# A change to a kernel

A Trainium2 kernel in raw Bass for eight cores. Each change is traced through the code before it is run; then its result is given, and at the end why.

## The inputs

From the reference program:

~~~python
kernel_name = 'mk_flamingo_gated_d1_seqx_r4_6cda47'
~~~

The reference program's inputs, by name, type and shape, before any split over the cores:

~~~text
x: float32 [16, 256, 512]
ctx_2048: float32 [16, 256, 512]
g_xattn: float32 [1]
g_ffn: float32 [1]
L0_xattn_time_decay: float32 [512]
L0_xattn_time_first: float32 [512]
L0_ffn_gate_w: float32 [8, 512]
L0_ffn_wd: float32 [8, 128, 512]
L0_ffn_bd: float32 [8, 128]
L0_ffn_wu: float32 [8, 512, 128]
L0_ffn_bu: float32 [8, 512]
L0_ffn_ws_d: float32 [128, 512]
L0_ffn_bs_d: float32 [128]
L0_ffn_ws_u: float32 [512, 128]
L0_ffn_bs_u: float32 [512]
~~~

## The kernel

This version passes the check below. Parts that the changes do not touch are left out, as marked.

~~~python
import numpy as np
import concourse.bass as bass
from concourse import mybir
from contextlib import ExitStack
B, T, C = 16, 256, 512
NE, BOT = 8, 128
P = 128
CORES = 8
ROWS = B * T // CORES
NT = ROWS // P
TILES_PER_SEQ = T // P
NC = C // P
NH = NE + 1
NG, PER_G = 3, 3
GROUP_H = PER_G * BOT
GROUP = [NE + GROUP_H, GROUP_H, GROUP_H]
GROUP_AT = [0, NC * GROUP[0], NC * (GROUP[0] + GROUP[1])]
WD_COLS = NC * sum(GROUP)
SLOT = P + 1
KB = 64
SPLIT_UP = 3
EPS = 1e-5
O_ID = 0
O_TD = O_ID + P
O_TF = O_TD + NC
O_GX = O_TF + NC
O_IOTA = O_GX + 2
N_SMALL = O_IOTA + NE
def build(nc, x, ctx, smalls, bias_up, bias_down, w_down, w_up, out):
    F32, F32R, U32 = mybir.dt.float32, mybir.dt.float32r, mybir.dt.uint32
    ACT = mybir.ActivationFunctionType
    ALU = mybir.AluOpType
    EXP_TANH, LN_EXP, GELU_TANH = "exp_and_others", "natural_log_exp_and_others", "gelu_and_others"
# ... lines 34 to 37 left out
    with stack:
        def sb(name, shape, dt=F32):
            return stack.enter_context(nc.sbuf_tensor(name, shape, dt))
        def ps(name, shape):
            return stack.enter_context(nc.psum_tensor(name, shape, F32))
        def sem(name):
            return stack.enter_context(nc.semaphore(name))
# ... lines 45 to 50 left out
        bu_raw = sb("bu_raw", [KB, C])
        bu = sb("bu", [P, C], F32R)
        bd_raw = sb("bd_raw", [NH, BOT])
        bd_hi, bd_lo = sb("bd_hi", [NH, BOT], F32R), sb("bd_lo", [NH, BOT], F32R)
        bd = sb("bd", [P, sum(GROUP)], F32R)
        pm = sb("pm", [P, P], F32R)
        sm = sb("sm", [P, N_SMALL])
# ... lines 58 to 66 left out
        act_h = sb("act_h", [P, NG, PER_G, BOT])
# ... lines 68 to 71 left out
        rate, decay = sb("rate", [P, NC]), sb("decay", [P, NC])
        s_old, s_new = sb("s_old", [P, NC]), sb("s_new", [P, NC])
        th2, tg = sb("th2", [P, 2]), sb("tg", [P, 2])
# ... lines 75 to 83 left out
        share = sb("share", [P, NT, NH])
# ... lines 85 to 94 left out
        def wd_pair(w, g, half):
            at, n = GROUP_AT[g] + 2 * half * GROUP[g], 2 * GROUP[g]
            return w[:, at:at + n]
# ... lines 98 to 100 left out
        HALVES, WHOLE = [(0, 2), (2, NC)], [(0, NC)]
        PARTS = [HALVES] + [WHOLE] * (NT - 1)
        CUTS = [HALVES] * NT
# ... lines 104 to 106 left out
        def parts_to(t, part=-1):
            return count_to(PARTS, t, part)
        def cuts_to(t, part=-1):
# ... lines 110 to 112 left out
        small_in, bu_in, bd_in = sem("small_in"), sem("bu_in"), sem("bd_in")
# ... lines 114 to 122 left out
        bu_zero, bu_hi_done, bu_done = sem("bu_zero"), sem("bu_hi_done"), sem("bu_done")
        bd_zero, bd_hi_done, bd_lo_done, bd_done = sem("bd_zero"), sem("bd_hi_done"), sem("bd_lo_done"), sem("bd_done")
        pm_done, comb_zero, parts_zero = sem("pm_done"), sem("comb_zero"), sem("parts_zero")
        u_split, tanh_done, tg_done = sem("u_split"), sem("tanh_done"), sem("tg_done")
        decay_step, scales_done, decay_row_done = sem("decay_step"), sem("scales_done"), sem("decay_row_done")
# ... lines 128 to 132 left out
        pv_done, pT_done = sem("pv_done"), sem("pT_done")
        sc_done, carry_done, scan_done, nd_done = sem("sc_done"), sem("carry_done"), sem("scan_done"), sem("nd_done")
        ln_done, r0_done, dr_done, r1_done = sem("ln_done"), sem("r0_done"), sem("dr_done"), sem("r1_done")
        y_done, yT_done, x1_done = sem("y_done"), sem("yT_done"), sem("x1_done")
        bn2_done, mv2_done, ve2_done = sem("bn2_done"), sem("mv2_done"), sem("ve2_done")
        rs2_done = sem("rs2_done")
        norm_done, normT_done = sem("norm_done"), sem("normT_done")
        n_hi_done, n_lo_done = sem("n_hi_done"), sem("n_lo_done")
        down_done, gate_step, th_done = sem("down_done"), sem("gate_step"), sem("th_done")
        parts_step, combT_sb = sem("parts_step"), sem("combT_sb")
        gelu_done, scale_done, hT_done = sem("gelu_done"), sem("scale_done"), sem("hT_done")
        h_out_done, h_lo_done = sem("h_out_done"), sem("h_lo_done")
        up_done, fin_done = sem("up_done"), sem("fin_done")
        GS = 8
        block = stack.enter_context(nc.Block())
        @block.sync
        def _(sp):
            def load_x(t):
                sp.dma_start(xs[:, t, :], x_d[t]).then_inc(x_in[t], 16)
            def load_ctx(t):
                sp.dma_start(cv[:, t, :], ctx_d[t]).then_inc(ctx_in[t], 16)
            def load_down(g):
                at = slice(GROUP_AT[g], GROUP_AT[g] + NC * GROUP[g])
                sp.dma_start(wd_raw[:, at], w_down[:, at]).then_inc(wd_in[g], 16)
            def load_up(g):
                at = slice(PER_G * g, PER_G * (g + 1))
                sp.dma_start(wu_raw[:, at, :].rearrange("p n c -> p (n c)"),
                             w_up[:, PER_G * g * C:PER_G * (g + 1) * C]).then_inc(wu_in[g], 16)
            load_x(0)
            sp.dma_start(sm[:, :], smalls).then_inc(small_in, 16)
            load_ctx(0)
            load_x(1)
            load_ctx(1)
            sp.dma_start(bd_raw[:, :], bias_down).then_inc(bd_in, 16)
            load_down(0)
            sp.dma_start(bu_raw[:, :], bias_up).then_inc(bu_in, 16)
            load_down(2)
            load_x(2)
            load_down(1)
            load_ctx(2)
            load_up(0)
            load_up(1)
            sp.wait_ge(down_done, NG)
            load_up(2)
            load_x(3)
            load_ctx(3)
            for t in range(NT):
                sp.wait_ge(fin_done, t + 1)
                sp.dma_start(out_d[t], xs[:, t, :]).then_inc(out_done[t], 16)
            for t in range(NT):
                sp.wait_ge(out_done[t], 16)
        @block.tensor
        def _(pe):
            def keep_warm(n):
                for _ in range(n):
                    nc.tensor.matmul(up_ps[:, 0:P], ident, ident, start=True, stop=True)
            def front_part(t, half, k):
                src = (cv, pk)[k]
                for c in (2 * half, 2 * half + 1):
                    last = nc.tensor.transpose(front_ps[:, c, k, :], src[:, t, c * P:(c + 1) * P], ident)
                return last
            def transpose_first():
                for half in range(2):
                    pe.wait_ge(p_done, half + 1)
                    front_part(0, half, 1)
                for half in range(2):
                    pe.wait_ge(pv_done, half + 1)
                    front_part(0, half, 0).then_inc(pT_done, 1)
            def transpose_front(t, half):
                pe.wait_ge(nd_done, NC * (t - 1) + 2 * half + 2)
                pe.wait_ge(pv_done, parts_to(t))
                front_part(t, half, 1)
                front_part(t, half, 0).then_inc(pT_done, 1)
            def transpose_y(t):
                if t >= 1:
                    pe.wait_ge(gelu_done, NG * (t - 1) + 2)
                for part, (a, b) in enumerate(CUTS[t]):
                    pe.wait_ge(y_done, cuts_to(t, part))
                    for c in range(a, b):
                        last = nc.tensor.transpose(down_ps[:, 1, c * P:(c + 1) * P], nd[:, t % 2, c, 0, 0:P], ident)
                last.then_inc(yT_done, 1)
            def transpose_normed(t):
                pe.wait_ge(norm_done, t + 1)
                if t >= 1:
                    pe.wait_ge(gelu_done, NG * (t - 1) + 3)
                for c in range(NC):
                    last = nc.tensor.transpose(down_ps[:, 2, c * P:(c + 1) * P], normed[:, c * P:(c + 1) * P], ident)
                last.then_inc(normT_done, 1)
            def add_bias(g):
                nc.tensor.matmul(down_ps[:, g, 0:GROUP[g]], pm[:, :], group_bias(g), start=False, stop=True) \
                    .then_inc(down_done, 1)
            def down_high(t, g):
                acc = down_ps[:, g, 0:GROUP[g]]
                if t >= 1:
                    pe.wait_ge(gelu_done, NG * (t - 1) + g + 1)
                if g == 0 and t >= 1:
                    pe.wait_ge(gate_step, GS * (t - 1) + 1)
                if g == 1:
                    pe.wait_ge(x1_done, t + 1)
                if g == 2:
                    pe.wait_ge(n_lo_done, t + 1)
                if t == 0:
                    pe.wait_ge(wd_hi_done[g], 2)
                for c in range(NC):
                    pe.wait_ge(n_hi_done, parts_to(t, c // 2 if len(PARTS[t]) > 1 else 0))
                    nc.tensor.matmul(acc, n_hi[:, c, :], wd_at(wd_hi, g, c), start=(c == 0), stop=False)
            def down_low(t, g):
                acc = down_ps[:, g, 0:GROUP[g]]
                pe.wait_ge(n_lo_done, t + 1)
# ... lines 242 to 251 left out
                if t == 0 and g == 0:
                    pe.wait_ge(bd_done, 32)
                    pe.wait_ge(pm_done, 2)
                add_bias(g)
            def transpose_h(t, g):
                j = NG * t + g
                pe.wait_ge(scale_done, j + 1)
                if j >= 2:
                    pe.wait_ge(h_out_done, j - 1)
                    if (j - 2) // NG >= SPLIT_UP:
                        pe.wait_ge(h_lo_done, low_to((j - 2) // NG, (j - 2) % NG))
                for i in range(PER_G):
                    last = nc.tensor.transpose(hT_ps[:, j % 2, i * P:(i + 1) * P], act_h[:, g, i, :], ident)
                last.then_inc(hT_done, 1)
            def transpose_shares(t):
                pe.wait_ge(parts_step, 2 * t + 2)
                pe.wait_ge(h_out_done, NG * t + 1)
                if t >= SPLIT_UP:
                    pe.wait_ge(h_lo_done, low_to(t, 0))
                nc.tensor.transpose(hT_ps[0:KB, t % 2, GROUP_H:GROUP_H + P],
                                    parts[:, t, :, :].rearrange("p k e -> p (k e)").bitcast(F32),
                                    ident)
            def add_shares(t):
                pe.wait_ge(combT_sb, t + 1)
                if t == 0:
                    pe.wait_ge(bu_done, 1)
                nc.tensor.matmul(up_ps[:, :], combT[:, :], bu[:, :], start=False, stop=False)
            def up_plain(t, i):
                g = i // PER_G
                pe.wait_ge(h_out_done, NG * t + g + 1)
                if i == 0 and t >= 1:
                    pe.wait_ge(fin_done, t)
                if t == 0:
                    pe.wait_ge(wu_in[g], 16)
                if i == NH - 1:
                    add_shares(t)
                mm = nc.tensor.matmul(up_ps[:, :], h_all[:, i, :], wu_raw[:, i, :], start=(i == 0), stop=(i == NH - 1))
                if i % PER_G == PER_G - 1:
                    mm.then_inc(up_done, 1)
            def up(t, g):
# ... lines 292 to 296 left out
                if t == SPLIT_UP:
                    pe.wait_ge(wu_hi_done, PER_G * (g + 1))
                for i in at:
                    nc.tensor.matmul(up_ps[:, :], h_hi[:, i, :], wu_hi[:, i, :], start=(i == 0), stop=False)
# ... lines 301 to 306 left out
                    pe.wait_ge(wu_lo_done[g], 16)
                for i in at:
                    last = nc.tensor.matmul(up_ps[:, :], h_hi[:, i, :], wu_lo[:, i, :], start=False,
                                            stop=(i == NH - 1))
                last.then_inc(up_done, 1)
            pe.wait_ge(small_in, 16)
            keep_warm(4)
            transpose_first()
            keep_warm(26)
            transpose_y(0)
            keep_warm(13)
            transpose_normed(0)
            keep_warm(2)
            down_high(0, 0)
            down_high(0, 1)
            down_low(0, 0)
            transpose_front(1, 0)
            transpose_front(1, 1)
            down_low(0, 1)
            down_high(0, 2)
            down_low(0, 2)
            transpose_h(0, 1)
            for i in range(PER_G):
                up_plain(0, i)
            transpose_shares(0)
            transpose_h(0, 2)
            up_plain(0, 3)
            up_plain(0, 4)
            transpose_y(1)
            for i in range(5, 8):
                up_plain(0, i)
            transpose_normed(1)
            up_plain(0, 8)
            for t in range(1, NT):
                for g in range(NG):
                    if g == 1 and t + 1 < NT:
                        transpose_front(t + 1, 0)
                        transpose_front(t + 1, 1)
                    down_high(t, g)
                    down_low(t, g)
                transpose_h(t, 1)
                if t < SPLIT_UP:
                    for i in range(PER_G):
                        up_plain(t, i)
                    transpose_shares(t)
                    transpose_h(t, 2)
                    up_plain(t, 3)
                    up_plain(t, 4)
                    transpose_y(t + 1)
                    for i in range(5, 8):
                        up_plain(t, i)
                    transpose_normed(t + 1)
                    up_plain(t, 8)
                else:
                    up(t, 0)
                    transpose_shares(t)
                    transpose_h(t, 2)
                    if t + 1 < NT:
                        transpose_y(t + 1)
                    up(t, 1)
                    if t + 1 < NT:
                        transpose_normed(t + 1)
                    up(t, 2)
        @block.scalar
        def _(act):
            def exp_k(t):
                act.wait_ge(nm1_done, t + 1)
                for a, b in PARTS[t]:
                    nc.scalar.activation(pk[:, t, a * P:b * P], xs[:, t, a * P:b * P], ACT.Exp,
                                         bias=nm1[:, t:t + 1], scale=rs1[:, t:t + 1]).then_inc(p_done, 1)
            def decay_rows(half):
                at = slice(2 * half, 2 * half + 2)
                nc.scalar.activation(decay_row[:, at, :, 1:SLOT],
                                     decay[:, at].unsqueeze(2).unsqueeze(3).to_broadcast([P, 2, 2, P]),
                                     ACT.Copy).then_inc(decay_row_done, 1)
            def scan_copy(t, half):
                if t >= 2:
                    act.wait_ge(y_done, cuts_to(t - 2))
                    act.wait_ge(carry_done, t)
                act.wait_ge(pT_done, 2 * t + half + 1)
                for c in (2 * half, 2 * half + 1):
                    nc.scalar.activation(nd[:, t % 2, c, :, 1:SLOT], front_ps[:, c, :, :],
                                         ACT.Copy, scale=s_old[:, c:c + 1]).then_inc(sc_done, 1)
            def reciprocals(t, part):
                a, b = CUTS[t][part]
                act.wait_ge(nd_done, NC * t + b)
                if t >= 2:
                    act.wait_ge(y_done, cuts_to(t - 2))
                nc.scalar.activation(recip[:, t % 2, a:b, :], nd[:, t % 2, a:b, 1, 0:P], ACT.Ln).then_inc(ln_done, 1)
                act.wait_ge(ln_done, cuts_to(t, part))
                nc.scalar.activation(recip[:, t % 2, a:b, :], recip[:, t % 2, a:b, :], ACT.Exp,
                                     scale=-1.0).then_inc(r0_done, 1)
            def norm_hi(t):
                act.wait_ge(normT_done, t + 1)
                if t >= 1:
                    act.wait_ge(down_done, NG * t)
                for a, b in PARTS[t]:
                    nc.scalar.activation(n_hi[:, a:b, :].rearrange("p c n -> p (c n)"),
                                         down_ps[:, 2, a * P:b * P], ACT.Copy).then_inc(n_hi_done, 1)
            def gelu(t, g):
                j = NG * t + g
                act.wait_ge(down_done, j + 1)
                if t >= 1:
                    act.wait_ge(hT_done, j - NG + 1)
                if g == 0:
                    act.wait_ge(gate_step, GS * t + 1)
                at = GROUP[g] - GROUP_H
                nc.scalar.activation(act_h[:, g, :, :].rearrange("p i b -> p (i b)"), down_ps[:, g, at:at + GROUP_H],
                                     ACT.Gelu).then_inc(gelu_done, 1)
            def gate_tanh(t):
                act.wait_ge(gate_step, GS * t + 3)
                nc.scalar.activation(th[:, t:t + 1], gap[:, t:t + 1], ACT.Tanh, scale=-0.5).then_inc(th_done, 1)
            def h_out(t, g):
                j = NG * t + g
                act.wait_ge(hT_done, j + 1)
                to = h_all if t < SPLIT_UP else h_hi
                if t not in (0, SPLIT_UP):
                    act.wait_ge(up_done, j - NG + 1)
                nc.scalar.activation(to[:, PER_G * g:PER_G * (g + 1), :].rearrange("p i n -> p (i n)"),
                                     hT_ps[:, j % 2, 0:GROUP_H], ACT.Copy).then_inc(h_out_done, 1)
            def shares_copy(t):
                act.wait_ge(hT_done, NG * t + NG)
                if t >= 1:
                    act.wait_ge(up_done, NG * t)
                else:
                    act.wait_ge(comb_zero, 1)
                nc.scalar.activation(combT[0:KB, :], hT_ps[0:KB, t % 2, GROUP_H:GROUP_H + P],
                                     ACT.Copy).then_inc(combT_sb, 1)
            def down_high(g, half):
                act.wait_ge(wd_in[g], 16)
                nc.scalar.activation(wd_pair(wd_hi, g, half), wd_pair(wd_raw, g, half),
                                     ACT.Copy).then_inc(wd_hi_done[g], 1)
            def down_negate(g, half):
                nc.scalar.activation(wd_pair(wd_lo, g, half), wd_pair(wd_raw, g, half),
                                     ACT.Copy, scale=-1.0).then_inc(wd_neg_done, 1)
            def place_bias(k, half, ready):
                act.wait_ge(ready, 1)
                nc.scalar.dma_start(bd[k:k + 1, NE:].rearrange("o (n b) -> o n b", b=BOT).bitcast(F32),
                                    half[:, :].bitcast(F32)).then_inc(bd_done, 16)
            def up_high(i):
                act.wait_ge(wu_in[i // PER_G], 16)
                nc.scalar.activation(wu_hi[:, i, :], wu_raw[:, i, :], ACT.Copy).then_inc(wu_hi_done, 1)
            def up_negate(i):
                act.wait_ge(wu_in[i // PER_G], 16)
                nc.scalar.activation(wu_lo[:, i, :], wu_raw[:, i, :], ACT.Copy, scale=-1.0).then_inc(wu_neg_done, 1)
            nc.scalar.preload_act_table_set(EXP_TANH)
            act.wait_ge(small_in, 16)
            nc.scalar.activation(th2[:, :], sm[:, O_GX:O_GX + 2], ACT.Tanh).then_inc(tanh_done, 1)
            nc.scalar.preload_act_table_set(LN_EXP)
            exp_k(0)
            nc.scalar.activation(rate[:, :], sm[:, O_TD:O_TD + NC], ACT.Exp).then_inc(decay_step, 1)
            act.wait_ge(u_split, 2)
            nc.scalar.activation(s_old[:, :], s_old[:, :], ACT.Exp, scale=-1.0).then_inc(scales_done, 1)
            act.wait_ge(decay_step, 1)
            nc.scalar.activation(decay[:, :], rate[:, :], ACT.Exp, scale=-1.0).then_inc(decay_step, 1)
            nc.scalar.activation(s_new[:, :], s_new[:, :], ACT.Exp).then_inc(scales_done, 1)
            act.wait_ge(decay_step, 2)
            decay_rows(0)
            act.wait_ge(scales_done, 1)
            scan_copy(0, 0)
            scan_copy(0, 1)
            decay_rows(1)
            act.wait_ge(bd_in, 16)
            nc.scalar.activation(bd_hi[:, :], bd_raw[:, :], ACT.Copy).then_inc(bd_hi_done, 1)
            reciprocals(0, 0)
            down_high(0, 0)
            reciprocals(0, 1)
            down_high(0, 1)
            act.wait_ge(bd_zero, 1)
            place_bias(0, bd_hi, bd_hi_done)
            place_bias(1, bd_lo, bd_lo_done)
            act.wait_ge(bu_in, 16)
            act.wait_ge(bu_zero, 1)
            nc.scalar.activation(bu[0:KB, :], bu_raw[:, :], ACT.Copy).then_inc(bu_hi_done, 1)
            down_high(2, 0)
            down_negate(2, 0)
            down_high(2, 1)
            down_negate(2, 1)
            down_high(1, 0)
            norm_hi(0)
            down_high(1, 1)
            exp_k(1)
            nc.scalar.preload_act_table_set(GELU_TANH)
            scan_copy(1, 0)
            scan_copy(1, 1)
            gelu(0, 0)
            gate_tanh(0)
            gelu(0, 1)
            h_out(0, 0)
            gelu(0, 2)
            nc.scalar.preload_act_table_set(LN_EXP)
            h_out(0, 1)
            reciprocals(1, 0)
            reciprocals(1, 1)
            shares_copy(0)
            h_out(0, 2)
            exp_k(2)
            nc.scalar.preload_act_table_set(GELU_TANH)
            norm_hi(1)
            gelu(1, 0)
            gate_tanh(1)
            scan_copy(2, 0)
            scan_copy(2, 1)
            gelu(1, 1)
            h_out(1, 0)
            gelu(1, 2)
            nc.scalar.preload_act_table_set(LN_EXP)
            h_out(1, 1)
            reciprocals(2, 0)
            reciprocals(2, 1)
            up_high(0)
            shares_copy(1)
            h_out(1, 2)
            exp_k(3)
            nc.scalar.preload_act_table_set(GELU_TANH)
            up_negate(0)
            norm_hi(2)
            up_high(1)
            up_negate(1)
            up_high(2)
            gelu(2, 0)
            gate_tanh(2)
            scan_copy(3, 0)
            scan_copy(3, 1)
            up_negate(2)
            gelu(2, 1)
            h_out(2, 0)
            up_high(3)
            gelu(2, 2)
            nc.scalar.preload_act_table_set(LN_EXP)
            h_out(2, 1)
            reciprocals(3, 0)
            reciprocals(3, 1)
            up_negate(3)
            shares_copy(2)
            h_out(2, 2)
            nc.scalar.preload_act_table_set(GELU_TANH)
            up_high(4)
            up_negate(4)
            up_high(5)
            up_negate(5)
            for i in range(6, NH):
                up_high(i)
            norm_hi(3)
            for i in range(6, NH):
                up_negate(i)
            gelu(3, 0)
            gate_tanh(3)
            gelu(3, 1)
            h_out(3, 0)
# ... lines 557 to 561 left out
        def _(dve):
            V = nc.vector
            def measure1(t):
                dve.wait_ge(x_in[t], 16)
                V.bn_stats(bn1[:, t, :], xs[:, t, :]).then_inc(bn1_done, 1)
            def merge1(t):
                dve.wait_ge(bn1_done, t + 1)
                V.bn_aggr(mv1[:, t, :], bn1[:, t, :]).then_inc(mv1_done, 1)
                dve.wait_ge(mv1_done, t + 1)
                V.tensor_scalar(ve1[:, t:t + 1], mv1[:, t, 1:2], EPS, None, ALU.add).then_inc(ve1_done, 1)
            def shift1(t):
                dve.wait_ge(rs1_done, t + 1)
                V.scalar_tensor_tensor(nm1[:, t:t + 1], mv1[:, t, 0:1], -1.0, rs1[:, t:t + 1], ALU.mult,
                                       ALU.mult).then_inc(nm1_done, 1)
            def weigh_ctx(t):
                dve.wait_ge(ctx_in[t], 16)
                for part, (a, b) in enumerate(PARTS[t]):
                    at = slice(a * P, b * P)
                    dve.wait_ge(p_done, parts_to(t, part))
                    V.tensor_tensor(cv[:, t, at], cv[:, t, at], pk[:, t, at], ALU.mult).then_inc(pv_done, 1)
            def carry(t):
                before = nd[:, t % 2, :, :, 0:1]
                if t >= 2:
                    dve.wait_ge(y_done, cuts_to(t - 2))
                if t % TILES_PER_SEQ == 0:
                    V.memset(before, 0.0).then_inc(carry_done, 1)
                else:
                    dve.wait_ge(scan_done, 2 * t)
                    V.tensor_copy(before, nd[:, (t - 1) % 2, :, :, P:SLOT]).then_inc(carry_done, 1)
            def scan(t, half):
                at = slice(2 * half, 2 * half + 2)
                dve.wait_ge(sc_done, NC * t + 2 * half + 2)
                dve.wait_ge(carry_done, t + 1)
                if t == 0:
                    dve.wait_ge(row_zero, 1)
                    dve.wait_ge(decay_row_done, half + 1)
                row = nd[:, t % 2, at, :, :].rearrange("p c k s -> p (c k s)")
                V.tensor_tensor_scan(row, decay_row[:, at, :, :].rearrange("p c k s -> p (c k s)"), row, 0.0,
                                     ALU.mult, ALU.add).then_inc(scan_done, 1)
            def present(t, half):
                dve.wait_ge(scan_done, 2 * t + half + 1)
                if t == 0:
                    dve.wait_ge(scales_done, 2)
                for c in (2 * half, 2 * half + 1):
                    V.scalar_tensor_tensor(nd[:, t % 2, c, :, 0:P], front_ps[:, c, :, :],
                                           s_new[:, c:c + 1], nd[:, t % 2, c, :, 0:P], ALU.mult,
                                           ALU.add).then_inc(nd_done, 1)
            def quotient(t, part):
                a, b = CUTS[t][part]
                r = recip[:, t % 2, a:b, :]
                num, den = nd[:, t % 2, a:b, 0, 0:P], nd[:, t % 2, a:b, 1, 0:P]
                dve.wait_ge(r0_done, cuts_to(t, part))
                V.tensor_tensor(den, den, r, ALU.mult).then_inc(dr_done, 1)
                dve.wait_ge(dr_done, cuts_to(t, part))
                V.scalar_tensor_tensor(r, den, 2.0, r, ALU.subtract, ALU.mult).then_inc(r1_done, 1)
                dve.wait_ge(r1_done, cuts_to(t, part))
                V.tensor_tensor(num, num, r, ALU.mult).then_inc(y_done, 1)
            def residual(t):
                dve.wait_ge(yT_done, t + 1)
                if t == 0:
                    dve.wait_ge(tg_done, 2)
                V.scalar_tensor_tensor(xs[:, t, :], down_ps[:, 1, :], tg[:, 0:1], xs[:, t, :], ALU.mult,
                                       ALU.add).then_inc(x1_done, 1)
            def stats2(t):
                dve.wait_ge(x1_done, t + 1)
                V.bn_stats(bn2[:, t, :], xs[:, t, :]).then_inc(bn2_done, 1)
                dve.wait_ge(bn2_done, t + 1)
                V.bn_aggr(mv2[:, t, :], bn2[:, t, :]).then_inc(mv2_done, 1)
                dve.wait_ge(mv2_done, t + 1)
                V.tensor_scalar(ve2[:, t:t + 1], mv2[:, t, 1:2], EPS, None, ALU.add).then_inc(ve2_done, 1)
            def norm(t):
                dve.wait_ge(rs2_done, t + 1)
                if t >= 1:
                    dve.wait_ge(normT_done, t)
                V.tensor_scalar(normed[:, :], xs[:, t, :], mv2[:, t, 0:1], rs2[:, t:t + 1], ALU.subtract,
                                ALU.mult).then_inc(norm_done, 1)
            def norm_lo(t):
                dve.wait_ge(n_hi_done, parts_to(t))
                if t >= 1:
                    dve.wait_ge(down_done, NG * t)
                V.tensor_tensor(n_lo[:, :, :].rearrange("p c n -> p (c n)"), down_ps[:, 2, :],
                                n_hi[:, :, :].rearrange("p c n -> p (c n)").bitcast(F32),
                                ALU.subtract).then_inc(n_lo_done, 1)
            def routing(t):
                base = GS * t
                dve.wait_ge(down_done, NG * t + 1)
                V.tensor_copy(lg[:, t, :], down_ps[:, 0, 0:NE]).then_inc(gate_step, 1)
                dve.wait_ge(gate_step, base + 1)
                V.max(top[:, t, :], lg[:, t, :]).then_inc(gate_step, 1)
                dve.wait_ge(gate_step, base + 2)
                V.tensor_tensor(gap[:, t:t + 1], top[:, t, 0:1], top[:, t, 1:2], ALU.subtract).then_inc(gate_step, 1)
                V.max_index(topi[:, t, :], top[:, t, :], lg[:, t, :]).then_inc(gate_step, 1)
                dve.wait_ge(gate_step, base + 4)
                V.tensor_scalar(first[:, t, :], iota, topi[:, t, 0:1], None, ALU.is_equal).then_inc(gate_step, 1)
                dve.wait_ge(gate_step, base + 5)
                V.scalar_tensor_tensor(both[:, t, 0, :], iota, topi[:, t, 1:2], first[:, t, :], ALU.is_equal,
                                       ALU.add).then_inc(gate_step, 1)
                V.scalar_tensor_tensor(both[:, t, 1, :], iota, topi[:, t, 1:2], first[:, t, :], ALU.is_equal,
                                       ALU.subtract).then_inc(gate_step, 1)
            def shares(t):
                dve.wait_ge(th_done, t + 1)
                dve.wait_ge(gate_step, GS * t + 7)
                V.scalar_tensor_tensor(share[:, t, 1:NH], both[:, t, 1, :], th[:, t:t + 1], both[:, t, 0, :], ALU.mult,
                                       ALU.add).then_inc(gate_step, 1)
            def down_low(g, c):
                dve.wait_ge(wd_hi_done[g], c // 2 + 1)
                V.tensor_tensor(wd_at(wd_lo, g, c), wd_at(wd_raw, g, c), wd_at(wd_hi, g, c).bitcast(F32),
                                ALU.subtract).then_inc(wd_lo_done, 1)
            def scale(t, g):
                j = NG * t + g
                dve.wait_ge(gelu_done, j + 1)
                if g == 0:
                    dve.wait_ge(gate_step, GS * t + GS)
                    if t == 0:
                        dve.wait_ge(share0_done, 1)
                V.tensor_tensor(act_h[:, g, :, :], act_h[:, g, :, :],
                                share[:, t, PER_G * g:PER_G * (g + 1)].unsqueeze(2).to_broadcast([P, PER_G, BOT]),
                                ALU.mult).then_inc(scale_done, 1)
            def h_low(t, g):
                j = NG * t + g
                at = slice(PER_G * g, PER_G * (g + 1))
                dve.wait_ge(h_out_done, j + 1)
                V.tensor_tensor(h_lo[:, at, :].rearrange("p i n -> p (i n)"), hT_ps[:, j % 2, 0:GROUP_H],
                                h_hi[:, at, :].rearrange("p i n -> p (i n)").bitcast(F32),
                                ALU.subtract).then_inc(h_lo_done, 1)
            def finish(t):
                dve.wait_ge(up_done, NG * t + NG)
                V.scalar_tensor_tensor(xs[:, t, :], up_ps[:, :], tg[:, 1:2], xs[:, t, :], ALU.mult,
                                       ALU.add).then_inc(fin_done, 1)
            V.memset(bd[:, :].bitcast(F32), 0.0).then_inc(bd_zero, 1)
            V.memset(combT[:, :].bitcast(F32), 0.0).then_inc(comb_zero, 1)
            V.memset(bu[:, :].bitcast(F32), 0.0).then_inc(bu_zero, 1)
            carry(0)
            measure1(0)
            merge1(0)
            dve.wait_ge(small_in, 16)
            V.tensor_scalar(s_old[:, :], sm[:, O_TF:O_TF + NC], 0.0, None, ALU.max).then_inc(u_split, 1)
            V.tensor_scalar(s_new[:, :], sm[:, O_TF:O_TF + NC], 0.0, None, ALU.min).then_inc(u_split, 1)
            shift1(0)
            dve.wait_ge(tanh_done, 1)
            for k, f in enumerate((-1.0, 0.5)):
                V.tensor_scalar(tg[:, k:k + 1], th2[:, k:k + 1], f, None, ALU.mult).then_inc(tg_done, 1)
            weigh_ctx(0)
            scan(0, 0)
            present(0, 0)
            scan(0, 1)
            present(0, 1)
            quotient(0, 0)
            quotient(0, 1)
            measure1(1)
            residual(0)
            stats2(0)
            merge1(1)
            norm(0)
            shift1(1)
            down_low(0, 0)
            down_low(0, 1)
            norm_lo(0)
            down_low(0, 2)
            down_low(0, 3)
            weigh_ctx(1)
            for c in range(NC):
                down_low(1, c)
            routing(0)
            shares(0)
            scale(0, 0)
            carry(1)
            scan(1, 0)
            present(1, 0)
            scale(0, 1)
            scan(1, 1)
            present(1, 1)
            scale(0, 2)
            quotient(1, 0)
            quotient(1, 1)
            measure1(2)
            residual(1)
            stats2(1)
            merge1(2)
            norm(1)
            shift1(2)
            norm_lo(1)
            weigh_ctx(2)
            finish(0)
            routing(1)
            shares(1)
            scale(1, 0)
            carry(2)
            scan(2, 0)
            present(2, 0)
            scale(1, 1)
            scan(2, 1)
            present(2, 1)
            scale(1, 2)
            measure1(3)
            quotient(2, 0)
            merge1(3)
            quotient(2, 1)
            shift1(3)
            residual(2)
            stats2(2)
            norm(2)
            weigh_ctx(3)
            norm_lo(2)
            finish(1)
            routing(2)
            shares(2)
            scale(2, 0)
            carry(3)
            scan(3, 0)
            present(3, 0)
            scale(2, 1)
            scan(3, 1)
            present(3, 1)
            scale(2, 2)
            quotient(3, 0)
            quotient(3, 1)
            residual(3)
            stats2(3)
# ... lines 781 to 793 left out
        def _(pool):
            Q = nc.gpsimd
            def rstd1(t):
                pool.wait_ge(ve1_done, t + 1)
                Q.tensor_tensor(rs1[:, t:t + 1], ve1[:, t:t + 1], mhalf[:, :], ALU.pow).then_inc(rs1_done, 1)
            def rstd2(t):
                pool.wait_ge(ve2_done, t + 1)
                Q.tensor_tensor(rs2[:, t:t + 1], ve2[:, t:t + 1], mhalf[:, :], ALU.pow).then_inc(rs2_done, 1)
            def share_parts(t):
                pool.wait_ge(gate_step, GS * t + GS)
                high = parts[:, t, :, 0:NH]
                Q.tensor_copy(high, share[:, t, :].unsqueeze(1).to_broadcast([P, 2, NH])).then_inc(parts_step, 1)
                pool.wait_ge(parts_step, 2 * t + 1)
                Q.tensor_tensor(parts[:, t, 0, NH:2 * NH], share[:, t, :], parts[:, t, 0, 0:NH].bitcast(F32),
                                ALU.subtract).then_inc(parts_step, 1)
            def up_residue(g):
                at = slice(PER_G * g, PER_G * (g + 1))
                raw, lo = (w[:, at, :].rearrange("p n c -> p (n c)") for w in (wu_raw, wu_lo))
                pool.wait_ge(wu_hi_done, PER_G * (g + 1))
                pool.wait_ge(wu_neg_done, PER_G * (g + 1))
                Q.dma_start(lo, raw, accum_op=ALU.add).then_inc(wu_lo_done[g], 16)
            Q.memset(mhalf[:, :], -0.5).then_inc(mhalf_done, 1)
            Q.memset(decay_row[:, :, :, 0:1], 0.0).then_inc(row_zero, 1)
            Q.memset(pm[:, :].bitcast(F32), 0.0).then_inc(pm_done, 1)
            Q.memset(parts[:, :, :, :].bitcast(F32), 0.0).then_inc(parts_zero, 1)
            Q.memset(share[:, :, 0], 2.0).then_inc(share0_done, 1)
            pool.wait_ge(pm_done, 1)
            Q.memset(pm[0:2, :].bitcast(F32), 1.0).then_inc(pm_done, 1)
            pool.wait_ge(mhalf_done, 1)
            rstd1(0)
            pool.wait_ge(bd_hi_done, 1)
            Q.tensor_tensor(bd_lo[:, :], bd_raw[:, :], bd_hi[:, :].bitcast(F32), ALU.subtract).then_inc(bd_lo_done, 1)
            pool.wait_ge(bu_hi_done, 1)
            pool.wait_ge(y_done, cuts_to(0))
            Q.tensor_tensor(bu[KB // 2:KB, :], bu_raw[KB // 2:KB, :], bu[KB // 2:KB, :].bitcast(F32),
                            ALU.subtract).then_inc(bu_done, 1)
            pool.wait_ge(bu_done, 1)
            rstd2(0)
            rstd1(1)
            pool.wait_ge(wd_neg_done, 2)
            at = slice(GROUP_AT[NG - 1], GROUP_AT[NG - 1] + NC * GROUP[NG - 1])
            Q.dma_start(wd_lo[:, at], wd_raw[:, at], accum_op=ALU.add).then_inc(wd_sum_done, 16)
            pool.wait_ge(parts_zero, 1)
            pool.wait_ge(share0_done, 1)
            share_parts(0)
            rstd2(1)
            rstd1(2)
            share_parts(1)
            rstd1(3)
            rstd2(2)
            share_parts(2)
            up_residue(0)
            rstd2(3)
            up_residue(1)
            up_residue(2)
            share_parts(3)
def kernel(x, ctx_2048, g_xattn, g_ffn, L0_xattn_time_decay, L0_xattn_time_first, L0_ffn_gate_w, L0_ffn_wd,
# ... lines 851 to 861 left out
    smalls = np.zeros((P, N_SMALL), np.float32)
# ... lines 863 to 877 left out
    aps = [nc.dram_tensor(name, v.shape, mybir.dt.from_np(v.dtype), kind="ExternalInput").ap()
           for name, v in per_core[0].items()]
    out = nc.dram_tensor("out", (ROWS, C), mybir.dt.float32, kind="ExternalOutput").ap()
# ... lines 881 to 884 left out
~~~

## The check

Each version is built for the chip and then run in the instruction-level simulator with its race detector on. The run must end, and the outputs must be finite and agree with the reference within bounds. A version can fail by a data race, a semaphore race, a deadlock, NaN or inf, wrong values, a read of memory that it has not written, or a refusal by the build. The simulator fills memory that was never written with NaN and refuses most reads of bytes that still belong to an earlier tile.

## Change 1, to the kernel above

~~~diff
--- before.py
+++ after.py
@@ -19,6 +19,7 @@
 SLOT = P + 1
 KB = 64
 SPLIT_UP = 3
+Y_AFTER, NORM_AFTER = [6, 5, 5], [9, 8, 8]
 EPS = 1e-5
 O_ID = 0
 O_TD = O_ID + P
@@ -159,16 +160,15 @@
                 sp.dma_start(wu_raw[:, at, :].rearrange("p n c -> p (n c)"),
                              w_up[:, PER_G * g * C:PER_G * (g + 1) * C]).then_inc(wu_in[g], 16)
             load_x(0)
-            sp.dma_start(sm[:, :], smalls).then_inc(small_in, 16)
             load_ctx(0)
             load_x(1)
             load_ctx(1)
             sp.dma_start(bd_raw[:, :], bias_down).then_inc(bd_in, 16)
             load_down(0)
+            load_x(2)
+            load_down(2)
+            load_down(1)
             sp.dma_start(bu_raw[:, :], bias_up).then_inc(bu_in, 16)
-            load_down(2)
-            load_x(2)
-            load_down(1)
             load_ctx(2)
             load_up(0)
             load_up(1)
@@ -195,14 +195,14 @@
                 for half in range(2):
                     pe.wait_ge(p_done, half + 1)
                     front_part(0, half, 1)
-                for half in range(2):
                     pe.wait_ge(pv_done, half + 1)
                     front_part(0, half, 0).then_inc(pT_done, 1)
-            def transpose_front(t, half):
-                pe.wait_ge(nd_done, NC * (t - 1) + 2 * half + 2)
+            def transpose_front(t):
                 pe.wait_ge(pv_done, parts_to(t))
-                front_part(t, half, 1)
-                front_part(t, half, 0).then_inc(pT_done, 1)
+                for half in range(2):
+                    pe.wait_ge(nd_done, NC * (t - 1) + 2 * half + 2)
+                    front_part(t, half, 1)
+                    front_part(t, half, 0).then_inc(pT_done, 1)
             def transpose_y(t):
                 if t >= 1:
                     pe.wait_ge(gelu_done, NG * (t - 1) + 2)
@@ -310,7 +310,7 @@
                                             stop=(i == NH - 1))
                 last.then_inc(up_done, 1)
             pe.wait_ge(small_in, 16)
-            keep_warm(4)
+            keep_warm(8)
             transpose_first()
             keep_warm(26)
             transpose_y(0)
@@ -320,52 +320,38 @@
             down_high(0, 0)
             down_high(0, 1)
             down_low(0, 0)
-            transpose_front(1, 0)
-            transpose_front(1, 1)
+            transpose_front(1)
             down_low(0, 1)
             down_high(0, 2)
             down_low(0, 2)
             transpose_h(0, 1)
-            for i in range(PER_G):
-                up_plain(0, i)
-            transpose_shares(0)
-            transpose_h(0, 2)
-            up_plain(0, 3)
-            up_plain(0, 4)
-            transpose_y(1)
-            for i in range(5, 8):
-                up_plain(0, i)
-            transpose_normed(1)
-            up_plain(0, 8)
-            for t in range(1, NT):
-                for g in range(NG):
-                    if g == 1 and t + 1 < NT:
-                        transpose_front(t + 1, 0)
-                        transpose_front(t + 1, 1)
-                    down_high(t, g)
-                    down_low(t, g)
-                transpose_h(t, 1)
+            for t in range(NT):
+                if t >= 1:
+                    for g in range(NG):
+                        down_high(t, g)
+                        down_low(t, g)
+                    transpose_h(t, 1)
                 if t < SPLIT_UP:
                     for i in range(PER_G):
                         up_plain(t, i)
                     transpose_shares(t)
                     transpose_h(t, 2)
-                    up_plain(t, 3)
-                    up_plain(t, 4)
+                    for i in range(3, Y_AFTER[t]):
+                        up_plain(t, i)
                     transpose_y(t + 1)
-                    for i in range(5, 8):
+                    up_plain(t, Y_AFTER[t])
+                    if t + 2 < NT:
+                        transpose_front(t + 2)
+                    for i in range(Y_AFTER[t] + 1, NORM_AFTER[t]):
                         up_plain(t, i)
                     transpose_normed(t + 1)
-                    up_plain(t, 8)
+                    for i in range(NORM_AFTER[t], NH):
+                        up_plain(t, i)
                 else:
                     up(t, 0)
                     transpose_shares(t)
                     transpose_h(t, 2)
-                    if t + 1 < NT:
-                        transpose_y(t + 1)
                     up(t, 1)
-                    if t + 1 < NT:
-                        transpose_normed(t + 1)
                     up(t, 2)
         @block.scalar
         def _(act):
@@ -439,26 +425,32 @@
             def down_negate(g, half):
                 nc.scalar.activation(wd_pair(wd_lo, g, half), wd_pair(wd_raw, g, half),
                                      ACT.Copy, scale=-1.0).then_inc(wd_neg_done, 1)
-            def place_bias(k, half, ready):
-                act.wait_ge(ready, 1)
-                nc.scalar.dma_start(bd[k:k + 1, NE:].rearrange("o (n b) -> o n b", b=BOT).bitcast(F32),
-                                    half[:, :].bitcast(F32)).then_inc(bd_done, 16)
+            def scale_h(t, g):
+                j = NG * t + g
+                act.wait_ge(gelu_done, j + 1)
+                act.wait_ge(gate_step, GS * t + GS)
+                for i in range(PER_G):
+                    e = PER_G * g + i
+                    last = nc.scalar.activation(act_h[:, g, i, :], act_h[:, g, i, :], ACT.Copy,
+                                                scale=share[:, t, e:e + 1])
+                last.then_inc(scale_done, 1)
             def up_high(i):
                 act.wait_ge(wu_in[i // PER_G], 16)
                 nc.scalar.activation(wu_hi[:, i, :], wu_raw[:, i, :], ACT.Copy).then_inc(wu_hi_done, 1)
             def up_negate(i):
                 act.wait_ge(wu_in[i // PER_G], 16)
                 nc.scalar.activation(wu_lo[:, i, :], wu_raw[:, i, :], ACT.Copy, scale=-1.0).then_inc(wu_neg_done, 1)
+            nc.scalar.dma_start(sm[:, :], smalls).then_inc(small_in, 16)
             nc.scalar.preload_act_table_set(EXP_TANH)
             act.wait_ge(small_in, 16)
             nc.scalar.activation(th2[:, :], sm[:, O_GX:O_GX + 2], ACT.Tanh).then_inc(tanh_done, 1)
             nc.scalar.preload_act_table_set(LN_EXP)
+            nc.scalar.activation(rate[:, :], sm[:, O_TD:O_TD + NC], ACT.Exp).then_inc(decay_step, 1)
+            act.wait_ge(decay_step, 1)
+            nc.scalar.activation(decay[:, :], rate[:, :], ACT.Exp, scale=-1.0).then_inc(decay_step, 1)
             exp_k(0)
-            nc.scalar.activation(rate[:, :], sm[:, O_TD:O_TD + NC], ACT.Exp).then_inc(decay_step, 1)
             act.wait_ge(u_split, 2)
             nc.scalar.activation(s_old[:, :], s_old[:, :], ACT.Exp, scale=-1.0).then_inc(scales_done, 1)
-            act.wait_ge(decay_step, 1)
-            nc.scalar.activation(decay[:, :], rate[:, :], ACT.Exp, scale=-1.0).then_inc(decay_step, 1)
             nc.scalar.activation(s_new[:, :], s_new[:, :], ACT.Exp).then_inc(scales_done, 1)
             act.wait_ge(decay_step, 2)
             decay_rows(0)
@@ -472,12 +464,6 @@
             down_high(0, 0)
             reciprocals(0, 1)
             down_high(0, 1)
-            act.wait_ge(bd_zero, 1)
-            place_bias(0, bd_hi, bd_hi_done)
-            place_bias(1, bd_lo, bd_lo_done)
-            act.wait_ge(bu_in, 16)
-            act.wait_ge(bu_zero, 1)
-            nc.scalar.activation(bu[0:KB, :], bu_raw[:, :], ACT.Copy).then_inc(bu_hi_done, 1)
             down_high(2, 0)
             down_negate(2, 0)
             down_high(2, 1)
@@ -487,67 +473,71 @@
             down_high(1, 1)
             exp_k(1)
             nc.scalar.preload_act_table_set(GELU_TANH)
+            act.wait_ge(bu_in, 16)
+            act.wait_ge(bu_zero, 1)
+            nc.scalar.activation(bu[0:KB, :], bu_raw[:, :], ACT.Copy).then_inc(bu_hi_done, 1)
             scan_copy(1, 0)
             scan_copy(1, 1)
             gelu(0, 0)
             gate_tanh(0)
             gelu(0, 1)
+            scale_h(0, 1)
             h_out(0, 0)
             gelu(0, 2)
             nc.scalar.preload_act_table_set(LN_EXP)
             h_out(0, 1)
             reciprocals(1, 0)
             reciprocals(1, 1)
+            exp_k(2)
+            nc.scalar.preload_act_table_set(GELU_TANH)
             shares_copy(0)
             h_out(0, 2)
-            exp_k(2)
-            nc.scalar.preload_act_table_set(GELU_TANH)
+            scan_copy(2, 0)
+            scan_copy(2, 1)
             norm_hi(1)
             gelu(1, 0)
             gate_tanh(1)
-            scan_copy(2, 0)
-            scan_copy(2, 1)
             gelu(1, 1)
+            up_high(0)
             h_out(1, 0)
             gelu(1, 2)
             nc.scalar.preload_act_table_set(LN_EXP)
             h_out(1, 1)
             reciprocals(2, 0)
             reciprocals(2, 1)
-            up_high(0)
+            exp_k(3)
+            nc.scalar.preload_act_table_set(GELU_TANH)
             shares_copy(1)
             h_out(1, 2)
-            exp_k(3)
-            nc.scalar.preload_act_table_set(GELU_TANH)
             up_negate(0)
+            scan_copy(3, 0)
+            scan_copy(3, 1)
             norm_hi(2)
             up_high(1)
             up_negate(1)
             up_high(2)
             gelu(2, 0)
             gate_tanh(2)
-            scan_copy(3, 0)
-            scan_copy(3, 1)
             up_negate(2)
             gelu(2, 1)
+            up_high(3)
             h_out(2, 0)
-            up_high(3)
             gelu(2, 2)
             nc.scalar.preload_act_table_set(LN_EXP)
             h_out(2, 1)
             reciprocals(3, 0)
             reciprocals(3, 1)
+            nc.scalar.preload_act_table_set(GELU_TANH)
             up_negate(3)
             shares_copy(2)
             h_out(2, 2)
-            nc.scalar.preload_act_table_set(GELU_TANH)
             up_high(4)
             up_negate(4)
             up_high(5)
             up_negate(5)
+            norm_hi(3)
             for i in range(6, NH):
                 up_high(i)
-            norm_hi(3)
             for i in range(6, NH):
                 up_negate(i)
             gelu(3, 0)
@@ -698,28 +688,30 @@
             V.tensor_scalar(s_old[:, :], sm[:, O_TF:O_TF + NC], 0.0, None, ALU.max).then_inc(u_split, 1)
             V.tensor_scalar(s_new[:, :], sm[:, O_TF:O_TF + NC], 0.0, None, ALU.min).then_inc(u_split, 1)
             shift1(0)
-            dve.wait_ge(tanh_done, 1)
-            for k, f in enumerate((-1.0, 0.5)):
-                V.tensor_scalar(tg[:, k:k + 1], th2[:, k:k + 1], f, None, ALU.mult).then_inc(tg_done, 1)
             weigh_ctx(0)
+            measure1(1)
             scan(0, 0)
             present(0, 0)
             scan(0, 1)
             present(0, 1)
+            dve.wait_ge(tanh_done, 1)
+            for k, f in enumerate((-1.0, 0.5)):
+                V.tensor_scalar(tg[:, k:k + 1], th2[:, k:k + 1], f, None, ALU.mult).then_inc(tg_done, 1)
             quotient(0, 0)
             quotient(0, 1)
-            measure1(1)
+            measure1(2)
             residual(0)
             stats2(0)
             merge1(1)
+            merge1(2)
             norm(0)
             shift1(1)
             down_low(0, 0)
             down_low(0, 1)
             norm_lo(0)
+            weigh_ctx(1)
             down_low(0, 2)
             down_low(0, 3)
-            weigh_ctx(1)
             for c in range(NC):
                 down_low(1, c)
             routing(0)
@@ -728,50 +720,47 @@
             carry(1)
             scan(1, 0)
             present(1, 0)
-            scale(0, 1)
+            shift1(2)
             scan(1, 1)
             present(1, 1)
             scale(0, 2)
             quotient(1, 0)
             quotient(1, 1)
-            measure1(2)
+            weigh_ctx(2)
             residual(1)
             stats2(1)
-            merge1(2)
             norm(1)
-            shift1(2)
+            carry(2)
+            scan(2, 0)
             norm_lo(1)
-            weigh_ctx(2)
-            finish(0)
+            present(2, 0)
+            measure1(3)
+            merge1(3)
             routing(1)
             shares(1)
             scale(1, 0)
-            carry(2)
-            scan(2, 0)
-            present(2, 0)
+            finish(0)
+            scan(2, 1)
             scale(1, 1)
-            scan(2, 1)
             present(2, 1)
+            shift1(3)
             scale(1, 2)
-            measure1(3)
             quotient(2, 0)
-            merge1(3)
             quotient(2, 1)
-            shift1(3)
+            weigh_ctx(3)
             residual(2)
             stats2(2)
             norm(2)
-            weigh_ctx(3)
+            carry(3)
+            scan(3, 0)
             norm_lo(2)
-            finish(1)
+            present(3, 0)
             routing(2)
             shares(2)
             scale(2, 0)
-            carry(3)
-            scan(3, 0)
-            present(3, 0)
+            finish(1)
+            scan(3, 1)
             scale(2, 1)
-            scan(3, 1)
             present(3, 1)
             scale(2, 2)
             quotient(3, 0)
@@ -799,6 +788,10 @@
             def rstd2(t):
                 pool.wait_ge(ve2_done, t + 1)
                 Q.tensor_tensor(rs2[:, t:t + 1], ve2[:, t:t + 1], mhalf[:, :], ALU.pow).then_inc(rs2_done, 1)
+            def place_bias(k, half, ready):
+                pool.wait_ge(ready, 1)
+                Q.dma_start(bd[k:k + 1, NE:].rearrange("o (n b) -> o n b", b=BOT).bitcast(F32),
+                            half[:, :].bitcast(F32)).then_inc(bd_done, 16)
             def share_parts(t):
                 pool.wait_ge(gate_step, GS * t + GS)
                 high = parts[:, t, :, 0:NH]
@@ -823,23 +816,25 @@
             rstd1(0)
             pool.wait_ge(bd_hi_done, 1)
             Q.tensor_tensor(bd_lo[:, :], bd_raw[:, :], bd_hi[:, :].bitcast(F32), ALU.subtract).then_inc(bd_lo_done, 1)
-            pool.wait_ge(bu_hi_done, 1)
-            pool.wait_ge(y_done, cuts_to(0))
-            Q.tensor_tensor(bu[KB // 2:KB, :], bu_raw[KB // 2:KB, :], bu[KB // 2:KB, :].bitcast(F32),
-                            ALU.subtract).then_inc(bu_done, 1)
-            pool.wait_ge(bu_done, 1)
+            pool.wait_ge(bd_zero, 1)
+            place_bias(0, bd_hi, bd_hi_done)
+            place_bias(1, bd_lo, bd_lo_done)
             rstd2(0)
             rstd1(1)
+            rstd1(2)
             pool.wait_ge(wd_neg_done, 2)
             at = slice(GROUP_AT[NG - 1], GROUP_AT[NG - 1] + NC * GROUP[NG - 1])
             Q.dma_start(wd_lo[:, at], wd_raw[:, at], accum_op=ALU.add).then_inc(wd_sum_done, 16)
             pool.wait_ge(parts_zero, 1)
             pool.wait_ge(share0_done, 1)
             share_parts(0)
+            pool.wait_ge(bu_hi_done, 1)
+            pool.wait_ge(nd_done, NC + NC)
+            Q.tensor_tensor(bu[KB // 2:KB, :], bu_raw[KB // 2:KB, :], bu[KB // 2:KB, :].bitcast(F32),
+                            ALU.subtract).then_inc(bu_done, 1)
             rstd2(1)
-            rstd1(2)
+            rstd1(3)
             share_parts(1)
-            rstd1(3)
             rstd2(2)
             share_parts(2)
             up_residue(0)
~~~

### Trace

1. The diff, in order.
 - Constants: `Y_AFTER, NORM_AFTER` are added, three entries each for t = 0..2.
 - sync queue: the `smalls` load leaves it; `load_x(2)`, `load_down(2)`, `load_down(1)` and the `bu_raw` load are reordered. Semaphores `small_in`, `x_in`, `wd_in`, `bu_in`.
 - PE: `transpose_first` interleaves halves, `transpose_front` loses its half argument, `keep_warm(8)`, and the main loop is merged, with `transpose_front(t + 2)` now inside the up loop. `front_ps`, `pT_done`, `up_ps`.
 - ACT: `place_bias` goes, `scale_h` comes (`act_h`, `share`, `scale_done`), the `sm` load comes, `bu` high copy moves, `exp_k`, `scan_copy`, `shares_copy`, `norm_hi`, `up_high` move.
 - DVE: `scale(0, 1)` goes; `measure1`, `merge1`, `shift1`, `carry`, `scan`, `finish`, `weigh_ctx` move.
 - Pool: `place_bias` comes, the `bu` subtraction moves behind `share_parts(0)` with `nd_done` 8, `rstd1(2)` and `rstd1(3)` move.

2. `sm` load. `nc.scalar.dma_start(sm[:, :], smalls).then_inc(small_in, 16)` is the first ACT instruction, and ACT, DVE and PE each wait for `small_in` 16 before using it. One increment source remains. The new sync order feeds separate semaphores per buffer, so no wait counts on load order.

3. `front_ps` has 4 x 2 x 128 fp32 = 4096 bytes per partition, so chunks 0,1 lie in one 2 KiB half and 2,3 in the next. Can ACT read half 0 while PE still writes it? `transpose_first` runs k=1 then k=0 for half 0 and increments `pT_done` to 1 on the last; `scan_copy(0, 0)` waits 1. PE then writes half 1 only. For t ≥ 1, `pe.wait_ge(nd_done, NC * (t - 1) + 2 * half + 2)` gives 2 and 4 for t=1, 6 and 8 for t=2, 10 and 12 for t=3: exactly the `present` reads of the earlier tile's half. `scan` waits for both `sc_done` counts before `present`, so ACT's reads precede too.

4. `nd` reuse. `scan_copy(2, half)` overwrites slot 0, which `transpose_y(0)` reads on PE. It waits `pT_done` 5 or 6, raised after `transpose_front(2)`; PE issued `transpose_y(0)` earlier, and the Trainium skill's TensorE page says matmuls complete in program order. It also waits `carry_done` 2, covering `carry(1)`'s read of slot 0. For t=3, `carry_done` 3 covers `carry(2)`'s read of slot 1. `carry(2)` follows `residual(1)` on DVE, and `residual(0)` already waited `yT_done` 1. These moved writes are ordered.

5. Merged PE loop. t=0: `Y_AFTER` 6 gives up_plain 3,4,5, `transpose_y(1)`, 6, `transpose_front(2)`, 7, 8, `transpose_normed(1)`. t=1: 3,4, y(2), 5, front(3), 6,7, normed(2), 8. t=2: the same with no front. Every i from 0 to 8 occurs once; `start` is at 0, `stop` at 8.

6. Does the new order close a cycle? ACT `exp_k(2)` needs `nm1_done` 3 from `shift1(2)`, which sits after `present(1, 0)`; that needs `scan_copy(1, ·)`, already issued. `rs1_done` 3 comes from Pool `rstd1(2)`, whose `ve1_done` 3 is raised early by `merge1(2)`. `scan_copy(2, ·)` needs `transpose_front(2)`, which needs `h_out(0, 2)` (earlier on ACT) and `weigh_ctx(2)`, fed by `exp_k(2)`, earlier on ACT. `carry(2)`, `scan(2, 0)` precede `norm_lo(1)`, whose `norm_hi(1)` follows `scan_copy(2, 1)`; no return edge appears. `rstd1(3)` needs `merge1(3)` after `present(2, 0)`, and that needs `norm_lo(1)`, fed by `rstd2(1)` earlier on Pool. `exp_k(3)` follows through `shift1(3)`. No cycle is visible.

7. Pool bias work. `place_bias` waits `bd_hi_done` or `bd_lo_done` and comes after `bd_zero`; both DMAs keep fp32 types and fill `bd_done` to 32, the total PE awaits. The `bu` subtraction waits `bu_hi_done` and `nd_done` 8, which is `present(1, 1)`; PE's `add_shares(0)` still waits `bu_done` 1. Nothing before it on DVE needs `bu_done`.

8. `scale_h(0, 1)`: is it legal and are its bytes ready? It reads `share[:, 0, 3:6]`, written by `shares(0)` as gate step 8, which it awaits; column 0 from Pool is not used. `act_h[:, 1]` comes from `gelu(0, 1)`, awaited as `gelu_done` 2. A [P,1] scale operand is legal on ScalarE. Data flow into it is sound.

9. What does its increment do to `scale_done`? Formerly only DVE raised it, in order j = 0, 1, 2. Now `scale(0, 0)` raises it on DVE (`.then_inc(scale_done, 1)`) and `scale_h(0, 1)` raises it on ACT (`last.then_inc(scale_done, 1)`). `transpose_h(t, g)` holds with `pe.wait_ge(scale_done, j + 1)`: value 1 for j=0. Which edge puts the ACT increment after the DVE one? `scale_h(0, 1)` waits `gelu_done` 2 and `gate_step` 8. Gate step 8 is raised by `shares(0)`, which is issued before `scale(0, 0)`, not after it. `gelu(0, 1)` waits only `down_done` 2, since the `hT_done` wait applies for t ≥ 1. No edge from `scale(0, 0)` reaches ACT before `scale_h(0, 1)`.

10. Is the wait for 1 really made? `transpose_h(0, 0)` is not called on a printed line, and part of `down_low` is left out. Yet ACT's `h_out(0, 0)` waits `hT_done` 1 and must pass before `gelu(0, 2)`, and therefore before `scale(0, 2)` can supply a third count. `hT_done` is raised only in `transpose_h`, and `h_out(0, 0)` uses `hT_ps` slot 0, written for j=0. So the wait with value 1 is required by printed lines. With the ACT count arriving first, PE would read `act_h[:, 0]` while DVE still multiplies it in place.

11. Later values. `scale(0, 2)` follows `gelu(0, 2)`, which ACT issues after `scale_h(0, 1)` and which the PSUM page's strict FIFO for ScalarE keeps behind it; so value 2 means both earlier scalings, and value 3 all. From t=1 only DVE raises the semaphore. The defect is confined to value 1.

12. By timing, one 384-element DVE multiply probably ends before three ACT copies end, so the values may come out right in one run. The ordering is nevertheless missing on every schedule: two increments from different engines can each meet the wait for 1. The overlap on `act_h[:, 0]` is the consequence. The forecast is a semaphore race on `scale_done`, ahead of a data race report for the same place; the other moves show no fault.

Verdict before the run: it fails with a semaphore race (chance of passing: 8 in 100).

### Result

The version failed with a semaphore race.

~~~text
SemaphoreRace: PE (I-235) waits for semaphore $185 scale_done >= 1, which can be met by DVE (I-1043) (incremented it to 1) and also by Activation (I-740) (incremented it to 2): on hardware the wait may pass after either.
~~~

## Trying a fix

Step 9 found this: the message's PE wait for `scale_done` >= 1 can be met by DVE (I-1043), `scale(0, 0)`, or by Activation (I-740), `scale_h(0, 1)`. The repair has to order the ACT increment after DVE's; a wait in `scale_h`, its only raiser, keeps every count.

~~~diff
--- before.py
+++ after.py
@@ -430,4 +430,5 @@
                 act.wait_ge(gelu_done, j + 1)
                 act.wait_ge(gate_step, GS * t + GS)
+                act.wait_ge(scale_done, j)
                 for i in range(PER_G):
                     e = PER_G * g + i
~~~

For j = 1 ACT now waits for `scale(0, 0)`, so only DVE can supply the first count. `scale(0, 2)` still follows `gelu(0, 2)`, behind `scale_h(0, 1)` on ACT, so the second count is ACT's. No cycle arises: `scale(0, 0)` needs `gelu(0, 0)`, gate step 8 and `share0_done`, none of which needs `scale_h`. The totals stay the same. The remaining risk is a fault in the many other moves that this race hid. Chance of passing: 80 in 100.

The patched version failed with a data race.

~~~text
RaceCondition: Serialization hazard (Pool instruction with Q7 core 2 reading SBUF partitions 32-47 then Pool instruction with Q7 core 0 reading SBUF partitions 32-47): the earlier instruction is Pool instruction #21 and engine Pool is only synchronized with Pool instructions through #20 when the current instruction issues; two Q7 cores both reading, or both writing, the same 16 SBUF partitions at the same time can corrupt data and hang the Pool engine (seen on trn2 hardware). Make the Pool engine wait for the earlier instruction's completion before it issues the current one.
Earlier instruction:
I-1296 :  PL TensorTensor wait:S[parts_step]>=1 out=[dt.float32r@parts_set+9:[[256, 128], [1, 9]]] in=[dt.float32@share_set:[[36, 128], [1, 9]], dt.float32@parts_set:[[256, 128], [1, 9]]] op=AluOpType.subtract  update:S[parts_step]++1
Current instruction:
[cut]
~~~

### A second try, on top of the first

The race on `scale_done` is gone; a Pool hazard that it hid now shows. Earlier is I-1296, Pool #21, the subtraction of `share_parts(0)`: its operands start at partition 0, so core 2 reads 32-47. The current instruction is cut off, but next on Pool comes the `bu` subtraction, which starts at `KB // 2` = 32, where core 0 serves 32-47. Its waits, `bu_hi_done` and `nd_done` 8, say nothing of #21; the change moved it behind `share_parts(0)`. A repair needs #21's completion, `parts_step` 2, before it. The mirrored slip follows: the change dropped `pool.wait_ge(bu_done, 1)`, so `rstd2(1)`, starting at partition 0, may have core 2 on 32-47 while core 0 still works there. Its `ve2_done` 2 does not depend on `bu_done`. Both waits are supplied.

~~~diff
--- before.py
+++ after.py
@@ -832,6 +832,8 @@
             pool.wait_ge(bu_hi_done, 1)
             pool.wait_ge(nd_done, NC + NC)
+            pool.wait_ge(parts_step, 2)
             Q.tensor_tensor(bu[KB // 2:KB, :], bu_raw[KB // 2:KB, :], bu[KB // 2:KB, :].bitcast(F32),
                             ALU.subtract).then_inc(bu_done, 1)
+            pool.wait_ge(bu_done, 1)
             rstd2(1)
             rstd1(3)
~~~

`parts_step` is raised by Pool alone, and its second count is the completion of #21, so the `bu` subtraction starts after it. `bu_done` 1 puts `rstd2(1)` after the subtraction. Both waits look back at instructions already issued on Pool, so neither closes a cycle, and no count changes. The other compute operands on Pool start at partition 0. What remains is a further fault among the moved PE, ACT and DVE steps, which the trace followed without finding one. Chance of passing: 86 in 100.

The patched version passed the check.

The run confirms that both faults are cured; the patched version was not run on a chip. The `bu_done` wait was not tested alone. The `scale_done` wait adds order that the data do not need: `scale_h(0, 1)` can no longer overlap `scale(0, 0)`. "The repair has to order the ACT increment after DVE's" is too strong: a semaphore of ACT's own would do and keep that overlap. "A repair needs #21's completion" is too strong as well: the subtraction put between `rstd1(1)` and `rstd1(2)`, with the waits that stood around it before the change, would not meet #21 either.

## Why change 1 failed

A wait must not be one that unordered increments of different engines can each meet; the first message gives that rule. In the passing kernel DVE alone raised `scale_done`, in j order.

The second message gives another: a Pool instruction must wait for an earlier one if two Q7 cores may otherwise both read, or both write, the same 16 partitions at once. Before the change, `cuts_to(0)` of `y_done` stood ahead of the `bu` subtraction, and results from `rstd1(0)` feed that count. `pool.wait_ge(bu_done, 1)` then kept every later Pool instruction, `share_parts(0)` included, behind the subtraction.

The first fault could also show on a chip (not run): the engines synchronize only through semaphores, so PE could transpose `act_h[:, 0]` while DVE still multiplies it in place. For the Pool pair the message itself speaks of corrupt data and a hung engine on trn2 hardware.

The trace in hindsight. The forecast was right about the first report; step 9 decided it. Step 12's clause that "the other moves show no fault" is false: the run of the first try found the Pool hazard. Step 7 followed the semaphores of the moved `bu` subtraction, but neither its start partition nor the removed `pool.wait_ge(bu_done, 1)`; no run tested that removal alone. One clause of step 4 is false: `TILES_PER_SEQ` is 2, so `carry(2)` is the `V.memset` of slot 0 and reads nothing of slot 1; the forecast does not rest on it. Step 10 inferred the call of `transpose_h(0, 0)`, which is on a left-out line; the first message confirms the wait. Step 12's guess that DVE ends first agrees with that run. Step 3's bank layout rests on an unprinted declaration. The overlap on `act_h[:, 0]` that the trace named as a consequence is absent from the patched version.

To carry over. When part of a job moves to another engine but keeps its completion semaphore, check for every wait value whether an increment from the new engine could arrive before the one the wait stands for. When a Pool instruction moves, compare its start partition with those of the Pool instructions that no wait now separates from it, before and behind, and keep or replace the waits that separated them.
